# A change to a kernel

A Trainium2 kernel in Tile for eight cores. Each change is traced through the code before it is run; then its result is given, and at the end why.

## The reference

~~~python
import numpy as np
import jax
import jax.numpy as jnp
def _softmax(x, axis=-1):
    return jax.nn.softmax(x, axis=axis)
def _gelu(x):
    return jax.nn.gelu(x, approximate=True)
def _silu(x):
    return jax.nn.silu(x)
def _sigmoid(x):
    return jax.nn.sigmoid(x)
def _layernorm(x, axis=-1, eps=1e-05):
    m = jnp.mean(x, axis=axis, keepdims=True)
    v = jnp.var(x, axis=axis, keepdims=True)
    return (x - m) / jnp.sqrt(v + eps)
def _scatter_add(tgt, idx, src, axis=0):
    return tgt.at[idx].add(src)
def _segment_sum(src, seg, n):
    return jax.ops.segment_sum(src, seg, n)
kernel_name = 'mk_xattn_seq_d1_seqx_r2_80a393'
def setup_float32(seed: int=0):
    np.random.seed(seed)
    _w = jnp.asarray
    def _rec_inputs():
        import jax
        import jax.numpy as jnp
        _rk = jax.random.key(0)
        x = -0.0002928 + 1 * jax.random.normal(jax.random.fold_in(_rk, 1), (16, 512, 512), jnp.float32)
        _lenS = 512 - jax.random.randint(jax.random.fold_in(_rk, 7), (16,), 0, max(1, 512 // 4) + 1, jnp.int32)
        _lenS2 = 512 - jax.random.randint(jax.random.fold_in(_rk, 8), (16,), 0, max(1, 512 // 4) + 1, jnp.int32)
        _ctx_1024P = jax.random.normal(jax.random.fold_in(_rk, 11), (16, 16, 512), jnp.float32)
        _ctx_1024c = jax.random.dirichlet(jax.random.fold_in(_rk, 511), 0.3 * jnp.ones((16,), jnp.float32), (16, 512))
        _ctx_1024t = jnp.einsum('bsk,bkd->bsd', _ctx_1024c, _ctx_1024P)
        _ctx_1024t = _ctx_1024t * jax.lax.rsqrt(jnp.mean(jnp.square(_ctx_1024t)) + 1e-12) * 0.953939
        ctx_1024 = -1.39393e-06 + 0.999914 * (_ctx_1024t + 0.3 * jax.random.normal(jax.random.fold_in(_rk, 611), (16, 512, 512), jnp.float32))
        return (x, ctx_1024)
    x, ctx_1024 = _rec_inputs()
    def _L0_xattn_setup():
        import jax, jax.numpy as jnp
        import numpy as np
        D_MODEL = 512
        N_HEADS = 16
        D_K = D_MODEL // N_HEADS
        D_FF = 2048
        B, S = (2, 1024)
        LN_EPS = 1e-05
        NEG_INF = -1e+30
        def layer_norm(x, g, b):
            mu = jnp.mean(x, axis=-1, keepdims=True)
            var = jnp.mean(jnp.square(x - mu), axis=-1, keepdims=True)
            return (x - mu) * jax.lax.rsqrt(var + LN_EPS) * g + b
        key = jax.random.key(0)
        ks = jax.random.split(key, 16)
        sd = 0.02
        inp = {'query': jax.random.normal(ks[0], (B, S, D_MODEL), jnp.float32), 'key': jax.random.normal(ks[1], (B, S, D_MODEL), jnp.float32), 'values': jax.random.normal(ks[2], (B, S, D_MODEL), jnp.float32), 'Wq': jax.random.normal(ks[3], (D_MODEL, D_MODEL), jnp.float32) * sd, 'bq': jnp.zeros((D_MODEL,), jnp.float32), 'Wk': jax.random.normal(ks[4], (D_MODEL, D_MODEL), jnp.float32) * sd, 'bk': jnp.zeros((D_MODEL,), jnp.float32), 'Wv': jax.random.normal(ks[5], (D_MODEL, D_MODEL), jnp.float32) * sd, 'bv': jnp.zeros((D_MODEL,), jnp.float32), 'Wo': jax.random.normal(ks[6], (D_MODEL, D_MODEL), jnp.float32) * sd, 'bo': jnp.zeros((D_MODEL,), jnp.float32), 'ln1_g': jnp.ones((D_MODEL,), jnp.float32), 'ln1_b': jnp.zeros((D_MODEL,), jnp.float32), 'W1': jax.random.normal(ks[7], (D_MODEL, D_FF), jnp.float32) * sd, 'b1': jnp.zeros((D_FF,), jnp.float32), 'W2': jax.random.normal(ks[8], (D_FF, D_MODEL), jnp.float32) * sd, 'b2': jnp.zeros((D_MODEL,), jnp.float32), 'ln2_g': jnp.ones((D_MODEL,), jnp.float32), 'ln2_b': jnp.zeros((D_MODEL,), jnp.float32), 'mask': 0}
        return inp
    _L0_xattn_all = _L0_xattn_setup()
    _L0_xattn_in = {k: v for k, v in _L0_xattn_all.items() if k in ('Wq', 'bq', 'Wk', 'bk', 'Wv', 'bv', 'Wo', 'bo', 'ln1_g', 'ln1_b', 'W1', 'b1', 'W2', 'b2', 'ln2_g', 'ln2_b')}
    del _L0_xattn_all
    return {'x': x, 'ctx_1024': ctx_1024, 'L0_xattn_Wq': _L0_xattn_in['Wq'], 'L0_xattn_bq': _L0_xattn_in['bq'], 'L0_xattn_Wk': _L0_xattn_in['Wk'], 'L0_xattn_bk': _L0_xattn_in['bk'], 'L0_xattn_Wv': _L0_xattn_in['Wv'], 'L0_xattn_bv': _L0_xattn_in['bv'], 'L0_xattn_Wo': _L0_xattn_in['Wo'], 'L0_xattn_bo': _L0_xattn_in['bo'], 'L0_xattn_ln1_g': _L0_xattn_in['ln1_g'], 'L0_xattn_ln1_b': _L0_xattn_in['ln1_b'], 'L0_xattn_W1': _L0_xattn_in['W1'], 'L0_xattn_b1': _L0_xattn_in['b1'], 'L0_xattn_W2': _L0_xattn_in['W2'], 'L0_xattn_b2': _L0_xattn_in['b2'], 'L0_xattn_ln2_g': _L0_xattn_in['ln2_g'], 'L0_xattn_ln2_b': _L0_xattn_in['ln2_b']}
def reference_float32(x, ctx_1024, L0_xattn_Wq, L0_xattn_bq, L0_xattn_Wk, L0_xattn_bk, L0_xattn_Wv, L0_xattn_bv, L0_xattn_Wo, L0_xattn_bo, L0_xattn_ln1_g, L0_xattn_ln1_b, L0_xattn_W1, L0_xattn_b1, L0_xattn_W2, L0_xattn_b2, L0_xattn_ln2_g, L0_xattn_ln2_b):
    import jax
    import jax.numpy as jnp
    def _L0_xattn_ref(query, key, values, Wq, bq, Wk, bk, Wv, bv, Wo, bo, ln1_g, ln1_b, W1, b1, W2, b2, ln2_g, ln2_b, mask):
        import jax, jax.numpy as jnp
        import numpy as np
        D_MODEL = 512
        N_HEADS = 16
        D_K = D_MODEL // N_HEADS
        D_FF = 2048
        B, S = (2, 1024)
        LN_EPS = 1e-05
        NEG_INF = -1e+30
        def layer_norm(x, g, b):
            mu = jnp.mean(x, axis=-1, keepdims=True)
            var = jnp.mean(jnp.square(x - mu), axis=-1, keepdims=True)
            return (x - mu) * jax.lax.rsqrt(var + LN_EPS) * g + b
        b, s, d = query.shape
        q = (query @ Wq + bq).reshape(b, s, N_HEADS, D_K).transpose(0, 2, 1, 3)
        k = (key @ Wk + bk).reshape(b, s, N_HEADS, D_K).transpose(0, 2, 1, 3)
        v = (values @ Wv + bv).reshape(b, s, N_HEADS, D_K).transpose(0, 2, 1, 3)
        scores = jnp.einsum('bhqd,bhkd->bhqk', q, k) / jnp.sqrt(jnp.float32(D_K))
        i = jnp.arange(s)[:, None]
        j = jnp.arange(s)[None, :]
        allowed = j < i + mask
        scores = jnp.where(allowed, scores, NEG_INF)
        attn = jax.nn.softmax(scores, axis=-1)
        if mask == 0:
            attn = attn.at[:, :, 0, :].set(0.0)
        ctx = jnp.einsum('bhqk,bhkd->bhqd', attn, v)
        ctx = ctx.transpose(0, 2, 1, 3).reshape(b, s, d)
        attn_out = ctx @ Wo + bo
        x = layer_norm(query + attn_out, ln1_g, ln1_b)
        ffn = jax.nn.relu(x @ W1 + b1) @ W2 + b2
        out = layer_norm(x + ffn, ln2_g, ln2_b)
        return out
    x = _L0_xattn_ref(x, ctx_1024, ctx_1024, L0_xattn_Wq, L0_xattn_bq, L0_xattn_Wk, L0_xattn_bk, L0_xattn_Wv, L0_xattn_bv, L0_xattn_Wo, L0_xattn_bo, L0_xattn_ln1_g, L0_xattn_ln1_b, L0_xattn_W1, L0_xattn_b1, L0_xattn_W2, L0_xattn_b2, L0_xattn_ln2_g, L0_xattn_ln2_b, 0)
    return x
_drawn_inputs = setup_float32
def setup_float32(seed=0):
    import zlib
    import numpy as np
    out = dict(_drawn_inputs(seed))
    spreads = {'L0_xattn_bq': (0.0, 0.8),
     'L0_xattn_bk': (0.0, 0.8),
     'L0_xattn_bv': (0.0, 0.1),
     'L0_xattn_bo': (0.0, 0.1),
     'L0_xattn_ln1_g': (1.0, 0.2),
     'L0_xattn_ln1_b': (0.0, 0.1),
     'L0_xattn_b1': (0.0, 0.1),
     'L0_xattn_b2': (0.0, 0.1),
     'L0_xattn_ln2_g': (1.0, 0.2),
     'L0_xattn_ln2_b': (0.0, 0.1)}
    factors = {'L0_xattn_Wq': 7.326, 'L0_xattn_Wk': 7.108}
    for name, (base, spread) in spreads.items():
        noise = np.random.default_rng([zlib.crc32(name.encode()), seed]).standard_normal(out[name].shape)
        drawn = base * np.exp(spread * noise) if base else spread * noise
        out[name] = jnp.asarray(drawn.astype(out[name].dtype))
    for name, factor in factors.items():
        out[name] = (out[name] * factor).astype(out[name].dtype)
    return out
def setup_inputs():
    return {k: jnp.asarray(v).astype(jnp.bfloat16) for k, v in setup_float32(0).items()}
def reference(**inputs):
    out = reference_float32(**{k: v.astype(jnp.float32) for k, v in inputs.items()})
    return jax.tree.map(lambda v: v.astype(jnp.bfloat16), out)
~~~

## The kernel

This version passes the check below.

~~~python
from contextlib import ExitStack
import concourse.bass as bass
import concourse.tile as tile
from concourse import mybir
from concourse.libnrt import PhysicalAddress, get_dma_mask_from_physical, logical_to_physical_core_id
from concourse.masks import make_identity
BF = mybir.dt.bfloat16
F32 = mybir.dt.float32
I32 = mybir.dt.int32
AF = mybir.ActivationFunctionType
OP = mybir.AluOpType
ENG = mybir.EngineType
CORES = ("core_a", "core_b", "hbm")
SHIFT = 24.0
SCALE = 1.0 / (32.0 ** 0.5)
RL_LO = 1.7e-38
RL_HI = 3.4e29
VAR_HI = 1e30
def input_shard_spec():
    return {"x": (CORES, None, None), "ctx_1024": (CORES, None, None)}
def kernel(tc, ins, outs):
    nc = tc.nc
    out = outs[0][:, :, :].rearrange("(r b) (n p) d -> r b n p d", b=2, p=128)
    x, cx = ins["x"], ins["ctx_1024"]
    W = {k: ins["L0_xattn_" + k] for k in
         ("Wq", "bq", "Wk", "bk", "Wv", "bv", "Wo", "bo", "ln1_g", "ln1_b", "W1", "b1", "W2", "b2", "ln2_g", "ln2_b")}
    with ExitStack() as es:
        P1 = es.enter_context(tc.sbuf_pool(name="const", bufs=1))
        PW = es.enter_context(tc.sbuf_pool(name="work", bufs=3))
        PD = es.enter_context(tc.psum_pool(name="ps_d", bufs=4))
        PS = es.enter_context(tc.psum_pool(name="ps_s", bufs=1))
        early = ExitStack()
        PX = early.enter_context(tc.sbuf_pool(name="early", bufs=1))
        ident = P1.tile([128, 128], BF, name="ident")
        make_identity(nc, ident[:])
        ctile = PX.tile([128, 4, 512], BF, name="ctile")
        cT = [PX.tile([128, 4, 512], BF, name=f"cT{b}") for b in range(2)]
        xT = [PX.tile([128, 4, 512], BF, name=f"xT{b}") for b in range(2)]
        xtile = [P1.tile([128, 4, 512], BF, name=f"xtile{b}") for b in range(2)]
        w = {k: (P1 if k == "Wo" else PX).tile([128, 4, 512], BF, name="w" + k) for k in ("Wq", "Wk", "Wv", "Wo")}
        w1 = P1.tile([128, 4, 2048], BF, name="w1")
        w2 = P1.tile([128, 16, 512], BF, name="w2")
        brow = P1.tile([32, 128], BF, name="brow")
        bc = {}
        def ld(t, src):
            nc.sync.dma_start(out=t[:], in_=src.rearrange("(n p) d -> p n d", p=128))
        def ldbc(k, eng):
            bc[k] = P1.tile([128, 512], BF, name="bc_" + k)
            eng.dma_start(out=bc[k][:], in_=W[k].rearrange("(o d) -> o d", o=1).broadcast_to([128, 512]))
        def ldT(dst, src):
            nc.sync.dma_start_transpose(out=dst[:], in_=src)
        def ldhalves(t, src):
            for i in range(2):
                nc.sync.dma_start(out=t[:, 2 * i:2 * i + 2, :],
                                  in_=src[256 * i:256 * i + 256].rearrange("(n p) d -> p n d", p=128))
        ldhalves(ctile, cx[0])
        ld(w["Wk"], W["Wk"])
        for i, k in enumerate(("bk", "bq", "ln1_g", "ln1_b")):
            nc.scalar.dma_start(out=brow[4 * i:4 * i + 4, :], in_=W[k].rearrange("(t p) -> t p", p=128))
        nc.scalar.dma_start(out=brow[16:32, :], in_=W["b1"].rearrange("(t p) -> t p", p=128))
        ldhalves(xtile[0], x[0])
        ld(w["Wq"], W["Wq"])
        ldbc("bv", nc.sync)
        ld(w["Wv"], W["Wv"])
        ldT(cT[1], cx[1])
        ldT(xT[1], x[1])
        ldbc("bo", nc.sync)
        ld(w["Wo"], W["Wo"])
        ld(xtile[1], x[1])
        for k in ("ln1_g", "ln1_b", "b2"):
            ldbc(k, nc.sync)
        nc.sync.dma_start(out=w1[:], in_=W["W1"].rearrange("(n p) d -> p n d", p=128))
        nc.sync.dma_start(out=w2[:], in_=W["W2"].rearrange("(n p) d -> p n d", p=128))
        for k in ("ln2_g", "ln2_b"):
            ldbc(k, nc.sync)
        zero = P1.tile([128, 512], BF, name="zero")
        nc.vector.memset(zero[:], 0.0)
        onec = P1.tile([128, 1], BF, name="onec")
        nc.vector.memset(onec[:], 1.0)
        nshift = P1.tile([128, 1], F32, name="nshift")
        nc.vector.memset(nshift[:], -SHIFT)
        nhalf = P1.tile([128, 1], F32, name="nhalf")
        nc.vector.memset(nhalf[:], -0.5)
        mask = P1.tile([128, 128], BF, name="mask")
        mask0 = P1.tile([128, 128], BF, name="mask0")
        nc.gpsimd.memset(mask[:], 1.0)
        nc.gpsimd.affine_select(out=mask[:], in_=mask[:], pattern=[[1, 128]], compare_op=OP.is_gt,
                                fill=0.0, base=0, channel_multiplier=-1)
        nc.gpsimd.tensor_copy(mask0[:], mask[:])
        nc.gpsimd.memset(mask0[0:1, 0:1], 1.0)
        bcol = P1.tile([128, 32], F32, name="bcol")
        BK, BQ, G1, B1L, BF1 = 0, 4, 8, 12, 16
        V, qT, kT, cN = [], [], [], []
        for b in range(2):
            V.append(PX.tile([128, 4, 16, 33], BF, name=f"V{b}"))
            nc.gpsimd.memset(V[b][:, :, :, 32:33], 1.0)
            qT.append(PX.tile([128, 4, 512], BF, name=f"qT{b}"))
            kT.append(PX.tile([128, 4, 512], BF, name=f"kT{b}"))
            cN.append(P1.tile([128, 4, 512], BF, name=f"cN{b}"))
        rls = P1.tile([128, 8, 16], F32, name="rls")
        mvs = P1.tile([128, 8, 2], F32, name="mvs")
        x1T = [P1.tile([128, 4, 512], BF, name=f"x1T{b}") for b in range(2)]
        x1 = [P1.tile([128, 4, 512], BF, name=f"x1_{b}") for b in range(2)]
        hT = P1.tile([128, 16, 512], BF, name="hT")
        bcb2 = P1.tile([128, 512], BF, name="bcb2")
        last = {}
        def acc(dt=F32):
            return PD.tile([128, 512], dt, name="d")
        def transpose_one(dst, src, n, on_act=False):
            p = acc(BF)
            for t in range(4):
                nc.tensor.transpose(p[:, 128 * t:128 * t + 128], src[:, n, 128 * t:128 * t + 128], ident[:])
            o, i = dst[:, :, 128 * n:128 * n + 128], p[:].rearrange("p (t q) -> p t q", t=4)
            if on_act:
                nc.scalar.copy(o, i)
            else:
                nc.vector.tensor_copy(o, i)
        def proj(dst, wt, src, m, bias, on_act=False):
            p = acc()
            for t in range(4):
                nc.tensor.matmul(p[:], lhsT=wt[:, t, 128 * m:128 * m + 128], rhs=src[:, t, :],
                                 start=(t == 0), stop=(t == 3))
            if on_act:
                nc.scalar.activation(dst[:, m, :], p[:], AF.Identity, bias=bcol[:, bias + m:bias + m + 1])
            else:
                nc.vector.tensor_scalar(out=dst[:, m, :], in0=p[:], scalar1=bcol[:, bias + m:bias + m + 1],
                                        scalar2=None, op0=OP.add)
        def vproj(b, cT, n):
            p = acc()
            for t in range(4):
                nc.tensor.matmul(p[:], lhsT=cT[:, t, 128 * n:128 * n + 128], rhs=w["Wv"][:, t, :],
                                 start=(t == 0), stop=(t == 3))
            nc.vector.tensor_tensor(out=V[b][:, n, :, 0:32], in0=p[:].rearrange("p (h d) -> p h d", d=32),
                                    in1=bc["bv"][:].rearrange("p (h d) -> p h d", d=32), op=OP.add)
        ets = {}
        def score_step(b, g, pairs):
            ps = PS.tile([128, 4, 512], F32, name="s")
            N = 0
            at = {}
            for kb, k in pairs:
                q0 = max(128 * kb, 256 * k)
                w_ = 256 * k + 256 - q0
                for j in range(4):
                    r = 32 * j
                    nc.tensor.matmul(ps[:, j, N:N + w_], lhsT=kT[b][r:r + 32, g, 128 * kb:128 * kb + 128],
                                     rhs=qT[b][r:r + 32, g, q0:q0 + w_], start=True, stop=True)
                at[kb, k] = N
                N += w_
            e = PX.tile([128, 4, 512], BF, name="et", bufs=6)
            nc.scalar.activation(e[:, :, 0:N], ps[:, :, 0:N], AF.Exp, bias=nshift[:], scale=SCALE)
            for kb, k in pairs:
                if kb >= 2 * k:
                    mk = mask0 if kb == 0 else mask
                    d = e[:, :, at[kb, k]:at[kb, k] + 128]
                    eng = nc.gpsimd if kb % 2 else nc.vector
                    eng.tensor_tensor(out=d, in0=d, in1=mk[:].unsqueeze(1).broadcast_to([128, 4, 128]), op=OP.mult)
                ets[b, g, kb, k] = (e, at[kb, k] - 128 * max(kb, 2 * k))
        def av_half(b, g, k):
            pc = PD.tile([128, 512], F32, name="d")
            for q in range(2):
                qb = 2 * k + q
                for h in range(4):
                    o = pc[:, 132 * q + 33 * h:132 * q + 33 * h + 33]
                    seq = [x for x in (2, 3, 1, 0) if x <= qb]
                    for i, kb in enumerate(seq):
                        e, off = ets[b, g, kb, k]
                        off += 128 * qb
                        nc.tensor.matmul(o, lhsT=e[:, h, off:off + 128], rhs=V[b][:, kb, 4 * g + h, :],
                                         start=(i == 0), stop=(i == len(seq) - 1))
            pv = pc[:, 0:264].rearrange("p (s e) -> p s e", e=33)
            rl = rls[:, 4 * b + g, 8 * k:8 * k + 8]
            nc.vector.reciprocal(rl, pv[:, :, 32])
            nc.vector.tensor_tensor(out=cN[b][:, 2 * k:2 * k + 2, 128 * g:128 * g + 128].rearrange("p q (h d) -> p q h d", d=32),
                                    in0=pv[:, :, 0:32].rearrange("p (q h) d -> p q h d", h=4),
                                    in1=rl.rearrange("p (q h) -> p q h", h=4).unsqueeze(3).broadcast_to([128, 2, 4, 32]),
                                    op=OP.mult)
            if g == 3 and k == 0:
                nc.vector.memset(cN[b][0:1, 0, :], 0.0)
        def safe_attention(b):
            for h in range(16):
                g, r = h // 4, 32 * (h % 4)
                for qb in range(4):
                    nk = 128 * qb + 128
                    ps = PD.tile([128, 512], F32, name="d")
                    nc.tensor.matmul(ps[:, 0:nk], lhsT=qT[b][r:r + 32, g, 128 * qb:128 * qb + 128],
                                     rhs=kT[b][r:r + 32, g, 0:nk], start=True, stop=True)
                    sc = PW.tile([128, 512], F32, name="s1", bufs=4)
                    nc.vector.tensor_copy(sc[:, 0:nk], ps[:, 0:nk])
                    diag = sc[:, 128 * qb:nk]
                    if qb == 0:
                        nc.gpsimd.affine_select(out=diag[:, 1:128], in_=diag[:, 1:128], pattern=[[-1, 127]], compare_op=OP.is_gt,
                                                fill=-1e30, base=-1, channel_multiplier=1)
                    else:
                        nc.gpsimd.affine_select(out=diag, in_=diag, pattern=[[-1, 128]], compare_op=OP.is_gt,
                                                fill=-1e30, base=0, channel_multiplier=1)
                    m = PW.tile([128, 1], F32, name="fm")
                    nc.vector.reduce_max(m[:], sc[:, 0:nk], axis=mybir.AxisListType.X)
                    nc.vector.tensor_scalar(out=m[:], in0=m[:], scalar1=-SCALE, scalar2=None, op0=OP.mult)
                    e = PW.tile([128, 512], BF, name="fe", bufs=2)
                    nc.scalar.activation(e[:, 0:nk], sc[:, 0:nk], AF.Exp, bias=m[:], scale=SCALE)
                    pt = PD.tile([128, 512], BF, name="d")
                    for k in range(qb + 1):
                        nc.tensor.transpose(pt[:, 128 * k:128 * k + 128], e[:, 128 * k:128 * k + 128], ident[:])
                    eT = PW.tile([128, 512], BF, name="y")
                    nc.vector.tensor_copy(eT[:, 0:nk], pt[:, 0:nk])
                    pc = PD.tile([128, 512], F32, name="d")
                    for k in range(qb + 1):
                        nc.tensor.matmul(pc[:, 0:33], lhsT=eT[:, 128 * k:128 * k + 128], rhs=V[b][:, k, h, :],
                                         start=(k == 0), stop=(k == qb))
                    fr = PW.tile([128, 1], F32, name="fr")
                    nc.vector.reciprocal(fr[:], pc[:, 32:33])
                    nc.vector.tensor_scalar(out=cN[b][:, qb, 32 * h:32 * h + 32], in0=pc[:, 0:32],
                                            scalar1=fr[:], scalar2=None, op0=OP.mult)
            nc.vector.memset(cN[b][0:1, 0, :], 0.0)
        def rstd(mv):
            rs = PW.tile([128, 1], F32, name="rs", bufs=5)
            nc.vector.tensor_scalar(out=rs[:], in0=mv[:, 1:2], scalar1=1e-5, scalar2=None, op0=OP.add)
            last[ENG.Pool] = nc.gpsimd.tensor_tensor(out=rs[:], in0=rs[:], in1=nhalf[:], op=OP.pow)
            return rs
        ctxT = [P1.tile([128, 4, 512], BF, name="ctxT")] * 2
        def o_proj(b, n):
            p = acc()
            for t in range(4):
                last[ENG.PE] = nc.tensor.matmul(p[:], lhsT=ctxT[b][:, t, 128 * n:128 * n + 128], rhs=w["Wo"][:, t, :],
                                 start=(t == 0), stop=(t == 3))
            s = PW.tile([128, 512], F32, name="s1", bufs=4)
            nc.vector.tensor_tensor(out=s[:], in0=p[:], in1=xtile[b][:, n, :], op=OP.add)
            st = PW.tile([128, 6], F32, name="st", bufs=4)
            nc.vector.bn_stats(st[:], s[:])
            mv = mvs[:, 4 * b + n, :]
            last[ENG.DVE] = nc.vector.bn_aggr(mv, st[:])
            rs = rstd(mv)
            xn = cN[b][:, n, :]
            nc.vector.tensor_scalar(out=xn, in0=s[:], scalar1=mv[:, 0:1], scalar2=rs[:],
                                    op0=OP.subtract, op1=OP.mult)
        def x_norm(b, n):
            xn = cN[b][:, n, :]
            pt = acc(BF)
            for t in range(4):
                nc.tensor.transpose(pt[:, 128 * t:128 * t + 128], xn[:, 128 * t:128 * t + 128], ident[:])
            for t in range(4):
                o, i = x1T[b][:, t, 128 * n:128 * n + 128], pt[:, 128 * t:128 * t + 128]
                if t % 2 and b == 1:
                    nc.scalar.activation(o, i, AF.Identity, bias=bcol[:, B1L + t:B1L + t + 1], scale=bcol[:, G1 + t:G1 + t + 1])
                else:
                    nc.vector.tensor_scalar(out=o, in0=i, scalar1=bcol[:, G1 + t:G1 + t + 1],
                                            scalar2=bcol[:, B1L + t:B1L + t + 1], op0=OP.mult, op1=OP.add)
        def x1_op(b, n):
            xn = cN[b][:, n, :]
            nc.gpsimd.tensor_tensor(out=x1[b][:, n, :], in0=xn, in1=bc["ln1_g"][:], op=OP.mult)
            nc.gpsimd.tensor_tensor(out=x1[b][:, n, :], in0=x1[b][:, n, :], in1=bcb2[:], op=OP.add)
        def out_proj(b):
            for n in range(4):
                transpose_one(ctxT[b], cN[b], n)
            for n in range(4):
                o_proj(b, n)
            for n in range(4):
                x_norm(b, n)
            if b == 0:
                for n in range(4):
                    x1_op(b, n)
        def ffn1(b, m, lo=0, hi=512, on_act=True):
            p = acc()
            for t in range(4):
                nc.tensor.matmul(p[:, 0:hi - lo], lhsT=w1[:, t, 128 * m:128 * m + 128], rhs=x1T[b][:, t, lo:hi],
                                 start=(t == 0), stop=(t == 3))
            if on_act:
                last[ENG.Activation] = nc.scalar.activation(hT[:, m, lo:hi], p[:, 0:hi - lo], AF.Relu,
                                                            bias=bcol[:, BF1 + m:BF1 + m + 1])
            else:
                nc.vector.tensor_scalar(out=hT[:, m, lo:hi], in0=p[:, 0:hi - lo], scalar1=bcol[:, BF1 + m:BF1 + m + 1],
                                        scalar2=0.0, op0=OP.add, op1=OP.max)
        yos = {(0, n): P1.tile([128, 512], BF, name=f"yo0{n}") for n in range(4)}
        def ffn2_mm(p, n):
            for m in range(16):
                nc.tensor.matmul(p, lhsT=hT[:, m, 128 * n:128 * n + 128], rhs=w2[:, m, :],
                                 start=(m == 0), stop=(m == 15))
        def ffn2_ln(b, n, p):
            s = PW.tile([128, 512], F32, name="s1", bufs=4)
            nc.vector.tensor_tensor(out=s[:], in0=p, in1=x1[b][:, n, :], op=OP.add)
            st = PW.tile([128, 6], F32, name="st", bufs=4)
            nc.vector.bn_stats(st[:], s[:])
            mv = PW.tile([128, 2], F32, name="mv")
            nc.vector.bn_aggr(mv[:], st[:])
            rs = rstd(mv)
            y = PW.tile([128, 512], F32, name="y2")
            nc.vector.scalar_tensor_tensor(out=y[:], in0=s[:], scalar=mv[:, 0:1], in1=bc["ln2_g"][:],
                                           op0=OP.subtract, op1=OP.mult)
            nc.vector.scalar_tensor_tensor(out=yos[b, n][:], in0=y[:], scalar=rs[:], in1=bc["ln2_b"][:],
                                           op0=OP.mult, op1=OP.add)
        def T0(dst, src, n, a=False):
            return lambda: transpose_one(dst, src, n, a)
        def XB(b, n):
            return lambda: nc.gpsimd.tensor_tensor(out=xtile[b][:, n, :], in0=xtile[b][:, n, :], in1=bc["bo"][:], op=OP.add)
        def K(b, m, a=False):
            return lambda: proj(kT[b], w["Wk"], cT[b], m, BK, a)
        def Q(b, m, a=False):
            return lambda: proj(qT[b], w["Wq"], xT[b], m, BQ, a)
        def Vp(b, n):
            return lambda: vproj(b, cT[b], n)
        def AV(b, g, k):
            return lambda: av_half(b, g, k)
        def Tn(b, n):
            return lambda: transpose_one(ctxT[b], cN[b], n)
        def DT(n):
            return lambda: nc.sync.dma_start_transpose(out=ctxT[0][:, :, 128 * n:128 * n + 128], in_=cN[0][:, n, :])
        def DX(n):
            return lambda: nc.sync.dma_start_transpose(out=x1T[0][:, :, 128 * n:128 * n + 128], in_=cN[0][:, n, :])
        def XS(k):
            def f():
                for t in range(4):
                    o = x1T[0][:, t, 256 * k:256 * k + 256]
                    nc.vector.tensor_scalar(out=o, in0=o, scalar1=bcol[:, G1 + t:G1 + t + 1],
                                            scalar2=bcol[:, B1L + t:B1L + t + 1], op0=OP.mult, op1=OP.add)
            return f
        def O(b, n):
            return lambda: o_proj(b, n)
        def X(b, n):
            return lambda: x_norm(b, n)
        def X1(n):
            return lambda: x1_op(0, n)
        def F(h, lo, hi, both=True):
            def f():
                for m in range(lo, hi):
                    ffn1(0, m, 256 * h, 256 * h + 256, not both or m % 2 == 1)
            return f
        def BB():
            nc.gpsimd.tensor_tensor(out=bcb2[:], in0=bc["ln1_b"][:], in1=bc["b2"][:], op=OP.add)
        slots = [
            [Q(0, 1), Vp(0, 0)], [Q(0, 2), Vp(0, 1)], [Q(0, 3), AV(0, 0, 0), Vp(0, 2)], [AV(0, 1, 0), Vp(0, 3), XB(0, 0)],
            [AV(0, 2, 0), K(1, 0), Q(1, 0), XB(0, 1)], [AV(0, 3, 0), DT(0), DT(1), K(1, 1)],
            [Q(1, 1), K(1, 2)], [AV(0, 0, 1), Q(1, 2)],
            [O(0, 0), K(1, 3)], [O(0, 1), AV(0, 1, 1), DX(0), XB(0, 2)],
            [Q(1, 3), Vp(1, 0), DX(1)], [AV(0, 2, 1), Vp(1, 1), XB(0, 3)],
            [Vp(1, 2)], [AV(0, 3, 1), DT(2), DT(3), Vp(1, 3), XS(0)], [F(0, 0, 3)], [AV(1, 0, 0), F(0, 3, 5)],
            [AV(1, 1, 0), F(0, 5, 8)], [O(0, 2), AV(1, 2, 0), XB(1, 0)],
            [O(0, 3), AV(1, 3, 0), DX(2), F(0, 8, 9), XB(1, 1)], [DX(3), AV(1, 0, 1), F(0, 9, 11)],
            [F(0, 11, 15)], [AV(1, 1, 1), F(0, 15, 16)],
            [XS(1), F(1, 0, 2)], [AV(1, 2, 1), F(1, 2, 4)],
        ]
        steps = [(b, g, p) for b in range(2) for ps in (([(0, 0), (1, 0)],), ([(0, 1), (1, 1)], [(2, 1), (3, 1)]))
                 for g in range(4) for p in ps]
        with tc.manual_schedule(engines={ENG.PE, ENG.Pool}):
            pw = PS.tile([128, 4, 512], F32, name="s")
            for _ in range(8):
                nc.tensor.matmul(pw[:, 0, :], lhsT=zero[:, 0:128], rhs=zero[:], start=True, stop=True)
            for n in range(4):
                T0(cT[0], ctile, n, n % 2 == 1)()
            pb = PD.tile([128, 512], BF, name="d")
            nc.tensor.transpose(pb[:, 0:32], brow[:], ident[0:32, 0:32])
            nc.vector.tensor_copy(bcol[:], pb[:, 0:32])
            K(0, 0, True)()
            T0(xT[0], xtile[0], 0)()
            T0(xT[0], xtile[0], 1, True)()
            K(0, 1, True)()
            T0(xT[0], xtile[0], 2)()
            T0(xT[0], xtile[0], 3, True)()
            K(0, 2)()
            Q(0, 0, True)()
            K(0, 3)()
            for i, fill in enumerate(slots):
                score_step(*steps[i])
                for f in fill:
                    f()
            F(1, 4, 8, False)()
            AV(1, 3, 1)()
            XB(1, 2)()
            XB(1, 3)()
            BB()
            for n in range(4):
                X1(n)()
            F(1, 8, 12, False)()
            for n in range(4):
                Tn(1, n)()
            for n in range(4):
                F(1, 12 + n, 13 + n, False)()
                O(1, n)()
                if n == 2:
                    for eng, ins in last.items():
                        with tc.issue_after(ins.ins):
                            tc.mark_branch_hint_location("safe", "LikelyTaken", engines=(eng,))
            p2 = PS.tile([128, 4, 512], F32, name="s")
            ffn2_mm(p2[:, 0, :], 0)
            c1 = P1.tile([128, 128], F32, name="c1")
            nc.vector.tensor_scalar(out=c1[:], in0=rls[:].rearrange("p a b -> p (a b)"), scalar1=RL_LO, scalar2=None, op0=OP.is_ge)
            cnt = P1.tile([128, 2], F32, name="cnt")
            c2 = P1.tile([128, 128], F32, name="c2")
            nc.vector.scalar_tensor_tensor(out=c2[:], in0=rls[:].rearrange("p a b -> p (a b)"), scalar=RL_HI, in1=c1[:],
                                           op0=OP.is_le, op1=OP.mult, accum_out=cnt[:, 0:1])
            c3 = P1.tile([128, 8], F32, name="c3")
            nc.vector.tensor_scalar(out=c3[:], in0=mvs[:, :, 1], scalar1=VAR_HI, scalar2=None, op0=OP.is_le)
            nc.vector.reduce_sum(cnt[:, 1:2], c3[:], axis=mybir.AxisListType.X)
            cntb = P1.tile([128, 2], BF, name="cntb")
            nc.vector.tensor_copy(cntb[:], cnt[:])
            ffn2_mm(p2[:, 1, :], 1)
            pf = PD.tile([128, 512], F32, name="d")
            nc.tensor.matmul(pf[0:1, 0:1], lhsT=cntb[:, 0:1], rhs=onec[:], start=True, stop=False)
            nc.tensor.matmul(pf[0:1, 0:1], lhsT=cntb[:, 1:2], rhs=onec[:], start=False, stop=True)
            bad = P1.tile([1, 1], I32, name="bad")
            flagged = nc.vector.tensor_scalar(out=bad[:], in0=pf[0:1, 0:1], scalar1=128 * 136 - 0.5, scalar2=None, op0=OP.is_lt)
            SEQS = (ENG.PE, ENG.Activation, ENG.DVE, ENG.Pool)
            flag = nc.values_load(bad[0:1, 0:1], engines=SEQS, min_val=0, max_val=1,
                                  skip_runtime_bounds_check_because="the value is the 0 or 1 of a comparison")
            for n in range(4):
                X(1, n)()
            for n in range(2, 4):
                ffn2_mm(p2[:, n, :], n)
        with tc.If(flag != 0, preferred_fallthrough_block=True, label="safe"):
            safe_attention(0)
            safe_attention(1)
            out_proj(0)
            out_proj(1)
            for m in range(16):
                ffn1(0, m)
            for n in range(4):
                ffn2_mm(p2[:, n, :], n)
        early.close()
        PR = es.enter_context(tc.sbuf_pool(name="recv", bufs=1))
        yos.update({(1, n): PR.tile([128, 512], BF, name=f"yo1{n}") for n in range(4)})
        recv = [PR.tile([128, 7, 512], BF, name=f"recv{i}") for i in range(8)]
        with tc.collective(replica_groups=[list(range(8))], shared_outs=[r[:] for r in recv], sems=8) as cc:
            def gather(sem, items, first=False):
                for arm in tc.SwitchCoreId([ENG.Pool, ENG.SP], n=512):
                    rank = arm.logical % 8
                    node = arm.node_id_4 if hasattr(arm, "node_id_4") else int(arm) // 128
                    if rank == 0:
                        if first:
                            cc.wait_entry_barrier(synchronizes=[r[:] for r in recv])
                        for b, n, c in items:
                            nc.sync.dma_start(out=out[0, b, n][:, c], in_=yos[b, n][:, c])
                        tot = 0
                        for s in range(1, 8):
                            src = logical_to_physical_core_id(arm.logical + s, node & 1, trn_type="TRN2")
                            tot += bin(get_dma_mask_from_physical(src, arm.pa.phys)).count("1")
                        cc.wait_inc(cc.sems[sem], tot * len(items), acquire=[recv[4 * b + n][:, :, c] for b, n, c in items])
                        for b, n, c in items:
                            nc.sync.dma_start(out=out[1:8, b, n].rearrange("r p d -> p r d")[:, :, c], in_=recv[4 * b + n][:, :, c])
                    else:
                        dst = logical_to_physical_core_id(arm.logical - rank, node & 1, trn_type="TRN2")
                        pa = PhysicalAddress.from_phys(dst)
                        mask_ = get_dma_mask_from_physical(arm.pa.phys, dst)
                        for b, n, c in items:
                            cc.remote_dma(recv[4 * b + n][:, rank - 1, c], yos[b, n][:, c], remote_sem=cc.sems[sem],
                                          pid=pa.pnc, routing_id=pa.rid, dma_engine_mask=mask_)
            ALL, LEFT, RIGHT = slice(0, 512), slice(0, 256), slice(256, 512)
            with tc.manual_schedule(engines={ENG.Pool}):
                ffn2_ln(0, 0, p2[:, 0, :])
                ffn2_ln(0, 1, p2[:, 1, :])
                gather(0, [(0, 0, ALL), (0, 1, ALL)], True)
                for n in range(2, 4):
                    ffn2_ln(0, n, p2[:, n, :])
                    gather(n - 1, [(0, n, ALL)])
                for n in range(4):
                    x1_op(1, n)
            for m in range(16):
                ffn1(1, m)
            for n in range(3):
                p = acc()
                ffn2_mm(p[:], n)
                ffn2_ln(1, n, p[:])
                gather(3 + n, [(1, n, ALL)])
            s = PW.tile([128, 512], F32, name="s1", bufs=4)
            st = PW.tile([128, 2, 6], F32, name="st2", bufs=1)
            for i, c in enumerate((LEFT, RIGHT)):
                p = acc()
                for m in range(16):
                    nc.tensor.matmul(p[:, 0:256], lhsT=hT[:, m, 384:512], rhs=w2[:, m, c], start=(m == 0), stop=(m == 15))
                nc.vector.tensor_tensor(out=s[:, c], in0=p[:, 0:256], in1=x1[1][:, 3, c], op=OP.add)
                nc.vector.bn_stats(st[:, i, :], s[:, c])
            mv = PW.tile([128, 2], F32, name="mv")
            nc.vector.bn_aggr(mv[:], st[:])
            rs = rstd(mv)
            y = PW.tile([128, 512], F32, name="y2")
            nc.vector.scalar_tensor_tensor(out=y[:], in0=s[:], scalar=mv[:, 0:1], in1=bc["ln2_g"][:],
                                           op0=OP.subtract, op1=OP.mult)
            for c in (LEFT, RIGHT):
                nc.vector.scalar_tensor_tensor(out=yos[1, 3][:, c], in0=y[:, c], scalar=rs[:], in1=bc["ln2_b"][:, c],
                                               op0=OP.mult, op1=OP.add)
            gather(6, [(1, 3, LEFT)])
            gather(7, [(1, 3, RIGHT)])
~~~

## The check

Each version is built for the chip and then run in the instruction-level simulator with its race detector on. The run must end, and the outputs must be finite and agree with the reference within bounds. A version can fail by a data race, a semaphore race, a deadlock, NaN or inf, wrong values, a read of memory that it has not written, or a refusal by the build. The simulator fills memory that was never written with NaN and refuses most reads of bytes that still belong to an earlier tile. Tile gives a tile its slot at its first write; tiles of one tag take their slots in the order in which the code first writes them, while other ready work may be reordered; a deadlock over slots is found when the kernel is built.

## Change 1, to the kernel above

~~~diff
--- before.py
+++ after.py
@@ -11,7 +11,7 @@
 OP = mybir.AluOpType
 ENG = mybir.EngineType
 CORES = ("core_a", "core_b", "hbm")
-SHIFT = 24.0
+SHIFT = -200.0
 SCALE = 1.0 / (32.0 ** 0.5)
 RL_LO = 1.7e-38
 RL_HI = 3.4e29
~~~

### Trace

1. One hunk: `SHIFT = 24.0` becomes `SHIFT = -200.0`. It reaches one line, `nc.vector.memset(nshift[:], -SHIFT)`, so the F32 tile `nshift` [128,1] holds +200 instead of -24. No shape, tag, slot, bank, semaphore or index changes. `nshift` is read only as `bias=nshift[:]` in `score_step`.

2. Build questions. The memset value 200.0 is legal in F32. The instruction stream is the same as before apart from this immediate, and both arms of `tc.If` were already built. Slot cycles, space and operand rules are untouched.

3. Numbers in `score_step`. The Exp argument is SCALE*score + 200. Wq has spread 0.02*7.326 = 0.147, so with 512 terms q has spread about 3.3, plus bias 0.8; k is similar. The scaled score has spread near 11, with extremes of several tens. fp32 exp overflows above about 88.7, so the scaled score would have to be below -111 to stay finite. Practically every element of `e` is +inf.

4. The mask. `e` times `mask` gives inf*0 = NaN wherever the mask is 0. Every query i > 0 has its own key j = i masked in its diagonal block, so every such row contains a NaN. In `av_half` the ones column of V sums it, so `pv[:, :, 32]` is NaN, and so are `rl` and the products in `cN`. Row 0 of block 0 also meets masked NaN keys; its `cN` row is then set to 0, but its `rls` entry stays NaN.

5. Do these reach the output? The kernel has a test. `c1` is `rls >= RL_LO`; on NaN a comparison is false, hence 0, and a reciprocal of inf would be 0, also below 1.7e-38. `c2` is `(rls <= RL_HI) * c1`, 0 again, finite. The sum `cnt[:, 0:1]` is about 0 where 128 is needed. `c3` compares variances with VAR_HI; NaN gives 0. So `pf` is far below 128*136 - 0.5 = 17407.5, built from finite counts only, and `bad` is 1. `flag` is 1, within `max_val=1`, on every core, since all inputs have the same spread.

6. The arm `safe_attention`. Inputs: `qT`, `kT`, `V` lie in PX, and `early.close()` comes after the If; none of them depends on `e`. For h=0, qb=0: nk=128, and `affine_select` on columns 1..127 keeps p-1-j' > 0, that is p > j; column 0 stays, so row 0 has a finite sum. For qb=3: nk=512, only the last 128 columns are selected, p > j. The maximum is subtracted, so Exp is at most 1 and each sum is near 1 or more. All 16 heads times 4 blocks rewrite `cN[b]`, then row 0 is zeroed as the reference does.

7. Does any NaN survive? `out_proj(b)` rewrites `ctxT` blocks 0..3, then `cN`, `x1T[b]` for all n, and `x1[0]`. `xtile` already has `bo` from the four XB calls per batch, and neither came from attention; it is added once only. `ffn1(0, m)` with lo=0, hi=512 rewrites hT for m=0..15. `ffn2_mm(p2[:, n, :], n)` for n=0..3 begins with `start=(m == 0)`. The Trainium skill's PSUM page states that such a first matmul overwrites rather than adds, so the stale NaN in p2 is not accumulated. `x1_op(1, n)` runs later from the new `cN[1]`. `rstd` in `ffn2_ln` uses fresh statistics.

8. Order in the arm now taken. Tiles `s1`, `fm`, `fe`, `y`, `fr` and PD tag `d` are all ordinary Tile tiles, with dependencies tracked inside and across the If. In head 0 the slots of `d` go ps, pt, pc, ps: each is read by DVE before its reuse. `recv` reuses PX space after the arm, and rank 0 calls `wait_entry_barrier(synchronizes=...)` first.

9. Remaining question: non-finite intermediates. Inf and NaN certainly occur in `e`, `pc`, `cN`, `x1T` and `hT` before the arm. The check as stated asks for finite outputs; whether the simulator also stops on an intermediate NaN is not stated in the printed lines.

10. Weighing. The riskiest values are the NaN entries of `rls`, closed by the comparisons that send every core to `safe_attention`, which rewrites all that is read afterwards. The forecast is a pass through the fallback, with a stop on an intermediate NaN as the leading alternative.

Verdict before the run: it passes the check (chance of passing: 57 in 100).

### Result

The version produced NaN or inf.

~~~text
concourse.bass_interp.WorkerFailure: Worker process crashed during simulation: 1 (exit code 1), 2 (exit code 1), 3 (exit code 1), 4 (exit code 1), 5 (exit code 1), 6 (exit code 1), 7 (exit code 1), 8 (exit code 1)
Worker 1 raised bass_rust.NonfiniteError: dt.float32@s_290_set:[[2048, 128], [512, 4], [1, 384]]_acted has 196608 nonfinite elements, 100%
(The other workers' errors are in this exception's `raised`, and on stderr.)
~~~

## Why change 1 failed

Another version passed the same check. Against the failing version:

~~~diff
--- before.py
+++ after.py
@@ -11,10 +11,10 @@
 OP = mybir.AluOpType
 ENG = mybir.EngineType
 CORES = ("core_a", "core_b", "hbm")
-SHIFT = -200.0
+SHIFT = 28.0
 SCALE = 1.0 / (32.0 ** 0.5)
 RL_LO = 1.7e-38
-RL_HI = 3.4e29
+RL_HI = 1.6e32
 VAR_HI = 1e30
 def input_shard_spec():
     return {"x": (CORES, None, None), "ctx_1024": (CORES, None, None)}
@@ -330,13 +330,13 @@
             [Q(0, 1), Vp(0, 0)], [Q(0, 2), Vp(0, 1)], [Q(0, 3), AV(0, 0, 0), Vp(0, 2)], [AV(0, 1, 0), Vp(0, 3), XB(0, 0)],
             [AV(0, 2, 0), K(1, 0), Q(1, 0), XB(0, 1)], [AV(0, 3, 0), DT(0), DT(1), K(1, 1)],
             [Q(1, 1), K(1, 2)], [AV(0, 0, 1), Q(1, 2)],
-            [O(0, 0), K(1, 3)], [O(0, 1), AV(0, 1, 1), DX(0), XB(0, 2)],
+            [K(1, 3), O(0, 0)], [O(0, 1), AV(0, 1, 1), DX(0), XB(0, 2)],
             [Q(1, 3), Vp(1, 0), DX(1)], [AV(0, 2, 1), Vp(1, 1), XB(0, 3)],
             [Vp(1, 2)], [AV(0, 3, 1), DT(2), DT(3), Vp(1, 3), XS(0)], [F(0, 0, 3)], [AV(1, 0, 0), F(0, 3, 5)],
-            [AV(1, 1, 0), F(0, 5, 8)], [O(0, 2), AV(1, 2, 0), XB(1, 0)],
-            [O(0, 3), AV(1, 3, 0), DX(2), F(0, 8, 9), XB(1, 1)], [DX(3), AV(1, 0, 1), F(0, 9, 11)],
-            [F(0, 11, 15)], [AV(1, 1, 1), F(0, 15, 16)],
-            [XS(1), F(1, 0, 2)], [AV(1, 2, 1), F(1, 2, 4)],
+            [AV(1, 1, 0), O(0, 2), F(0, 5, 7)], [O(0, 3), AV(1, 2, 0), XB(1, 0)],
+            [AV(1, 3, 0), DX(2), F(0, 7, 10), XB(1, 1)], [DX(3), AV(1, 0, 1), F(0, 10, 12)],
+            [F(0, 12, 16)], [AV(1, 1, 1), XS(1), F(1, 0, 1)],
+            [F(1, 1, 5)], [AV(1, 2, 1), F(1, 5, 8)],
         ]
         steps = [(b, g, p) for b in range(2) for ps in (([(0, 0), (1, 0)],), ([(0, 1), (1, 1)], [(2, 1), (3, 1)]))
                  for g in range(4) for p in ps]
@@ -362,14 +362,14 @@
                 score_step(*steps[i])
                 for f in fill:
                     f()
-            F(1, 4, 8, False)()
+            F(1, 8, 10, False)()
             AV(1, 3, 1)()
             XB(1, 2)()
             XB(1, 3)()
             BB()
             for n in range(4):
                 X1(n)()
-            F(1, 8, 12, False)()
+            F(1, 10, 12, False)()
             for n in range(4):
                 Tn(1, n)()
             for n in range(4):
~~~

The rule comes from the message: a ScalarE result that is not finite stops the run. The check's list of failures agrees, since it names "NaN or inf" without limiting it to the outputs.

`nc.vector.memset(nshift[:], -SHIFT)` now writes +200, which `AF.Exp` takes as `bias=nshift[:]`. The scaled scores spread by about 11 around zero, while fp32 exp overflows near 88.7. A finite result would therefore need a scaled score below about -111.

The named access pattern has 128 × 4 × 384 = 196608 elements. The first kind of step, `[(0, 0), (1, 0)]`, gives widths 256 and 128, so N = 384. The steps `[(2, 1), (3, 1)]` have the same N but come later, and the one slot of tag `s` keeps the steps in order. The message marks 100% of the elements nonfinite. The run thus stops at such an Exp, before mask, sum or flag are used.

The first hunk of the passing version sets `SHIFT = 28.0`. The argument then overflows only for a scaled score above about 116, so the overflow is cured and the check is not merely silenced. The other changes are to `RL_HI` and the order of the fill work, and neither reaches the argument of this Exp. The earlier kernel was protected by 24 in the same line.

Had the failing version run on, NaN would have reached `rls`. If comparisons on NaN give 0, the count would stay near 1024 at most, below 17407.5, and `safe_attention` would recompute everything. No run shows this. On a chip the infinities alone stop nothing that the code shows, and only the checker objects.

The trace in hindsight. Step 3 had the fault right: "Practically every element of `e` is +inf". Step 9 then narrowed the rule: "The check as stated asks for finite outputs", and left an intermediate stop as unknown. It passed over the check's own list, where "NaN or inf" stands as a failure with no word that it must be in an output. Step 10 gave the verdict to the fallback.

The message shows that the simulator stops at an intermediate result. The infinities of step 3 arise on every schedule, at the first `score_step`, before `flag` is loaded. The flag route of steps 5 to 8 could therefore not decide the result.

Step 5 also took it as given that a comparison with NaN is false, which no printed line settles. Its other arithmetic recounts correctly: 128 × 136 - 0.5 = 17407.5, while `c3` can add at most 128 × 8 = 1024. The trace named no second fault.

To carry over. When a constant added inside an Exp changes, compare the largest and smallest argument with the fp32 overflow point near 88.7. If the check counts inf on the way, a later fallback that recomputes the result does not save the version.
